# Attention phase: softmax denominators from summed exponentials, half-width value accumulator, per-head-pair output tail, finer layernorm steps, new pool sizes

A Trainium2 kernel in Tile, reviewed for correctness before it was run.

## The reference

~~~python
import numpy as np
import jax
import jax.numpy as jnp
def _softmax(x, axis=-1):
    return jax.nn.softmax(x, axis=axis)
def _gelu(x):
    return jax.nn.gelu(x, approximate=True)
def _silu(x):
    return jax.nn.silu(x)
def _sigmoid(x):
    return jax.nn.sigmoid(x)
def _layernorm(x, axis=-1, eps=1e-05):
    m = jnp.mean(x, axis=axis, keepdims=True)
    v = jnp.var(x, axis=axis, keepdims=True)
    return (x - m) / jnp.sqrt(v + eps)
def _scatter_add(tgt, idx, src, axis=0):
    return tgt.at[idx].add(src)
def _segment_sum(src, seg, n):
    return jax.ops.segment_sum(src, seg, n)
kernel_name = 'mk_seq_preln_d1_jaxref_r2_746ca2'
def setup_inputs(seed: int=0):
    np.random.seed(seed)
    _w = jnp.asarray
    def _L0_attn_setup():
        import jax, jax.numpy as jnp
        import numpy as np
        B, S, E, H = (2, 1024, 512, 16)
        HD = E // H
        LAMBDA_INIT = 0.8
        EPS = 1e-06
        key = jax.random.key(seed)
        ks = jax.random.split(key, 8)
        return {'x': jax.random.normal(ks[0], (B, S, E), dtype=jnp.float32), 'w_qkv': jax.random.normal(ks[1], (E, 3 * E), dtype=jnp.float32) * E ** (-0.5), 'wo': jax.random.normal(ks[2], (E, E), dtype=jnp.float32) * E ** (-0.5), 'lambda_q1': jax.random.normal(ks[3], (HD,), dtype=jnp.float32) * 0.1, 'lambda_q2': jax.random.normal(ks[4], (HD,), dtype=jnp.float32) * 0.1, 'lambda_k1': jax.random.normal(ks[5], (HD,), dtype=jnp.float32) * 0.1, 'lambda_k2': jax.random.normal(ks[6], (HD,), dtype=jnp.float32) * 0.1, 'norm_w': jnp.ones((H, HD), dtype=jnp.float32)}
    _L0_attn_in = _L0_attn_setup()
    def _L0_ffn_setup():
        import jax, jax.numpy as jnp
        import numpy as np
        def _bitlinear(x, w_latent):
            scale = jax.lax.stop_gradient(jnp.clip(jnp.mean(jnp.abs(w_latent), axis=1, keepdims=True), 1e-05, None))
            tern = jnp.clip(jnp.round(w_latent / scale), -1.0, 1.0)
            w = w_latent + jax.lax.stop_gradient(tern - w_latent)
            return x @ (w * scale).T
        key = jax.random.key(seed)
        ks = jax.random.split(key, 6)
        dim, hidden, rank = (512, 2048, 16)
        B, S = (4, 2048)
        x = jax.random.normal(ks[0], (B, S, dim), dtype=jnp.float32)
        w_fc = 0.02 * jax.random.normal(ks[1], (hidden, dim), dtype=jnp.float32)
        w_proj = 0.02 * jax.random.normal(ks[2], (dim, hidden), dtype=jnp.float32)
        u = 0.02 * jax.random.normal(ks[3], (hidden, rank), dtype=jnp.float32)
        v = 0.02 * jax.random.normal(ks[4], (rank, dim), dtype=jnp.float32)
        fast_b = jax.random.normal(ks[5], (rank, rank), dtype=jnp.float32)
        gate = jnp.float32(0.05)
        return {'x': x, 'fast_b': fast_b, 'w_fc': w_fc, 'w_proj': w_proj, 'u': u, 'v': v, 'gate': gate}
    _L0_ffn_in = _L0_ffn_setup()
    _d = {'L0_attn_x': _L0_attn_in['x'], 'L0_attn_w_qkv': _L0_attn_in['w_qkv'], 'L0_attn_wo': _L0_attn_in['wo'], 'L0_attn_lambda_q1': _L0_attn_in['lambda_q1'], 'L0_attn_lambda_q2': _L0_attn_in['lambda_q2'], 'L0_attn_lambda_k1': _L0_attn_in['lambda_k1'], 'L0_attn_lambda_k2': _L0_attn_in['lambda_k2'], 'L0_attn_norm_w': _L0_attn_in['norm_w'], 'L0_ffn_fast_b': _L0_ffn_in['fast_b'], 'L0_ffn_w_fc': _L0_ffn_in['w_fc'], 'L0_ffn_w_proj': _L0_ffn_in['w_proj'], 'L0_ffn_u': _L0_ffn_in['u'], 'L0_ffn_v': _L0_ffn_in['v'], 'L0_ffn_gate': _L0_ffn_in['gate']}
    _x0 = _d['L0_attn_x']
    _d['L0_attn_x'] = jax.random.normal(jax.random.fold_in(jax.random.key(seed), 1), (8, 1024, 512), dtype=_x0.dtype)
    del _x0
    return _d
def reference(L0_attn_x, L0_attn_w_qkv, L0_attn_wo, L0_attn_lambda_q1, L0_attn_lambda_q2, L0_attn_lambda_k1, L0_attn_lambda_k2, L0_attn_norm_w, L0_ffn_fast_b, L0_ffn_w_fc, L0_ffn_w_proj, L0_ffn_u, L0_ffn_v, L0_ffn_gate):
    def _L0_attn_ref(x, w_qkv, wo, lambda_q1, lambda_q2, lambda_k1, lambda_k2, norm_w):
        import jax, jax.numpy as jnp
        import numpy as np
        B, S, E, H = (2, 1024, 512, 16)
        HD = E // H
        LAMBDA_INIT = 0.8
        EPS = 1e-06
        b, s, e = x.shape
        qkv = x @ w_qkv
        q, k, v = jnp.split(qkv, 3, axis=-1)
        def to_heads(t):
            return t.reshape(b, s, H, HD).transpose(0, 2, 1, 3)
        q, k, v = (to_heads(q), to_heads(k), to_heads(v))
        q1, q2 = jnp.split(q, 2, axis=-1)
        k1, k2 = jnp.split(k, 2, axis=-1)
        scale = 1.0 / jnp.sqrt(jnp.asarray(HD, dtype=x.dtype))
        a1 = jax.nn.softmax(jnp.einsum('bhsd,bhtd->bhst', q1, k1) * scale, axis=-1)
        a2 = jax.nn.softmax(jnp.einsum('bhsd,bhtd->bhst', q2, k2) * scale, axis=-1)
        lam = jnp.exp(jnp.dot(lambda_q1, lambda_k1)) - jnp.exp(jnp.dot(lambda_q2, lambda_k2)) + LAMBDA_INIT
        a = a1 - lam * a2
        out = jnp.einsum('bhst,bhtd->bhsd', a, v)
        rms = jnp.sqrt(jnp.mean(out * out, axis=-1, keepdims=True) + EPS)
        out_n = out / rms * norm_w[None, :, None, :] * (1.0 - LAMBDA_INIT)
        out_cat = out_n.reshape(b, H * s, HD)
        out_final = out_cat.transpose(0, 2, 1).reshape(b, s, e)
        return out_final @ wo
    def _L0_ffn_ref(x, fast_b, w_fc, w_proj, u, v, gate):
        import jax, jax.numpy as jnp
        import numpy as np
        def _bitlinear(x, w_latent):
            scale = jax.lax.stop_gradient(jnp.clip(jnp.mean(jnp.abs(w_latent), axis=1, keepdims=True), 1e-05, None))
            tern = jnp.clip(jnp.round(w_latent / scale), -1.0, 1.0)
            w = w_latent + jax.lax.stop_gradient(tern - w_latent)
            return x @ (w * scale).T
        h = _bitlinear(x, w_fc) + gate * (x @ v.T @ fast_b.T @ u.T)
        r = jnp.maximum(h, 0.0)
        return _bitlinear(r * r, w_proj)
    x = L0_attn_x
    x = x + _L0_attn_ref(_layernorm(x, axis=-1), L0_attn_w_qkv, L0_attn_wo, L0_attn_lambda_q1, L0_attn_lambda_q2, L0_attn_lambda_k1, L0_attn_lambda_k2, L0_attn_norm_w)
    x = x + _L0_ffn_ref(_layernorm(x, axis=-1), L0_ffn_fast_b, L0_ffn_w_fc, L0_ffn_w_proj, L0_ffn_u, L0_ffn_v, L0_ffn_gate)
    return x
_drawn_inputs = setup_inputs
def setup_inputs(seed=0):
    import zlib
    import numpy as np
    out = dict(_drawn_inputs(seed))
    spreads = {'L0_attn_norm_w': (1.0, 0.2)}
    factors = {'L0_attn_lambda_q1': 2.892,
     'L0_attn_lambda_k1': 5.667,
     'L0_attn_lambda_k2': 3.179,
     'L0_ffn_fast_b': 8.0,
     'L0_ffn_u': 8.0,
     'L0_ffn_v': 8.0}
    for name, (base, spread) in spreads.items():
        noise = np.random.default_rng([zlib.crc32(name.encode()), seed]).standard_normal(out[name].shape)
        drawn = base * np.exp(spread * noise) if base else spread * noise
        out[name] = jnp.asarray(drawn.astype(out[name].dtype))
    for name, factor in factors.items():
        out[name] = (out[name] * factor).astype(out[name].dtype)
    return out
~~~

## The kernel before

This version passed the check below.

~~~python
from contextlib import ExitStack
import concourse.bass as bass
import concourse.tile as tile
from concourse import mybir
from concourse.masks import make_identity
from concourse._compat import with_exitstack
F32 = mybir.dt.float32
F32R = mybir.dt.float32r
AF = mybir.ActivationFunctionType
ALU = mybir.AluOpType
AX = mybir.AxisListType
ET = mybir.EngineType
PSUM = bass.MemoryType.PSUM
DRAM = bass.MemoryType.DRAM
P = 128
LN_EPS = 1e-5
RMS_EPS = 1e-6
LAMBDA_INIT = 0.8
@with_exitstack
def attention_phase(ctx, tc, consts, x, w_qkv, wo, lq1, lq2, lk1, lk2, norm_w, x1_dram, dpool):
    nc = tc.nc
    B, S, E = x.shape
    H, HD = norm_w.shape
    KC = E // P
    NS = S // P
    NHP = H // 2
    HS = S // 2
    SCALE = float(HD) ** -0.5
    ident, neg_half = consts
    wpool = ctx.enter_context(tc.tile_pool(name="a_w", bufs=1))
    wqk = wpool.tile([P, KC, 2 * E], F32, name="wqk")
    wv = wpool.tile([P, KC, E], F32, name="wv")
    wo_sb = wpool.tile([P, KC, E], F32, name="wo_sb")
    nw = wpool.tile([P, NHP, 2, 2, HD], F32, name="nw")
    nlam = wpool.tile([P, 1], F32, name="nlam")
    ones = wpool.tile([P, HD], F32, name="ones")
    nc.gpsimd.memset(ones, 1.0)
    one2 = wpool.tile([P, P], F32R, name="one2")
    nms = [wpool.tile([P, HS], F32R, name=f"nms{i}") for i in range(3)]
    for t in (one2, *nms):
        nc.gpsimd.memset(t.bitcast(F32), 0.0)
    for sm in range(2):
        nc.gpsimd.memset(one2[64 * sm : 64 * sm + 2, :].bitcast(F32), 1.0)
    wsrc = w_qkv.rearrange("(kc p) n -> p kc n", p=P)
    nc.sync.dma_start(wqk, wsrc[:, :, : 2 * E])
    with tc.tile_pool(name="a_stage", bufs=1) as stage:
        lam_in = stage.tile([P, 4, HD], F32, name="lam_in")
        for i, src in enumerate((lq1, lq2, lk1, lk2)):
            nc.sync.dma_start(lam_in[:, i, :], src.partition_broadcast(P))
        lam_pr = stage.tile([P, 2, HD], F32, name="lam_pr")
        nc.vector.tensor_mul(lam_pr, lam_in[:, 0:2, :], lam_in[:, 2:4, :])
        lam_s = stage.tile([P, 2], F32, name="lam_s")
        nc.vector.tensor_reduce(lam_s, lam_pr, AX.X, ALU.add)
        lam_e = stage.tile([P, 2], F32, name="lam_e")
        nc.scalar.activation(lam_e, lam_s, AF.Exp)
        nc.vector.tensor_sub(nlam, lam_e[:, 1:2], lam_e[:, 0:1])
        nc.vector.tensor_scalar_add(nlam, nlam, -LAMBDA_INIT)
        nw_in = stage.tile([P, NHP, 2, HD], F32, name="nw_in")
        nc.sync.dma_start(
            nw_in.rearrange("p a h d -> p (a h d)"),
            norm_w.rearrange("h d -> (h d)").partition_broadcast(P),
        )
        for sh in range(2):
            nc.vector.tensor_scalar_mul(nw[:, :, :, sh, :], nw_in, 1.0 - LAMBDA_INIT)
    nc.sync.dma_start(wv, wsrc[:, :, 2 * E :])
    nc.sync.dma_start(wo_sb, wo.rearrange("(kc p) n -> p kc n", p=P))
    p_x = ctx.enter_context(tc.tile_pool(name="a_x", bufs=2))
    p_hT = ctx.enter_context(tc.tile_pool(name="a_hT", bufs=1))
    p_v = ctx.enter_context(tc.tile_pool(name="a_v", bufs=2))
    p_pc = ctx.enter_context(tc.tile_pool(name="a_pc", bufs=3))
    p_tk = ctx.enter_context(tc.tile_pool(name="a_tk", bufs=4))
    p_tq = ctx.enter_context(tc.tile_pool(name="a_tq", bufs=5))
    p_e = ctx.enter_context(tc.tile_pool(name="a_e", bufs=6))
    p_o = ctx.enter_context(tc.tile_pool(name="a_o", bufs=2))
    p_s = ctx.enter_context(tc.tile_pool(name="a_s", bufs=4))
    p_y = ctx.enter_context(tc.tile_pool(name="a_y", bufs=1))
    ps_mx = ctx.enter_context(tc.tile_pool(name="a_ps_mx", bufs=3, space=PSUM))
    ps_1 = ctx.enter_context(tc.tile_pool(name="a_ps_1", bufs=4, space=PSUM))
    ps_acc = ctx.enter_context(tc.tile_pool(name="a_ps_acc", bufs=1, space=PSUM))
    hT_of, v_of, qk_of, og_of = {}, {}, {}, {}
    def one_bank():
        return ps_1.tile([P, 512], F32, tag="one", name="one")
    def begin_batch(b):
        hT_of[b] = p_hT.tile([P, KC, S], F32, tag="hT", name="hT")
        v_of[b] = p_v.tile([P, NS, E], F32, tag="v", name="v")
        qk_of[b] = dpool.tile([2, E, 4, S], F32, tag="qk", name="qk", bufs=2)
    def norm_tile(b, t):
        xs = p_x.tile([P, E], F32, tag="x", name="xs")
        nc.sync.dma_start(xs, x[b, t * P : (t + 1) * P])
        bs = p_s.tile([P, 6], F32, tag="bs", name="bs")
        mv = p_s.tile([P, 2], F32, tag="mv", name="mv")
        nc.vector.bn_stats(bs, xs)
        nc.vector.bn_aggr(mv, bs)
        rs = p_s.tile([P, 1], F32, tag="rs", name="rs")
        nc.gpsimd.tensor_scalar(rs, mv[:, 1:2], LN_EPS, 1.0, ALU.add, ALU.mult)
        nc.gpsimd.tensor_tensor(rs, rs, neg_half[:, 0:1], ALU.pow)
        nc.vector.tensor_scalar(xs, xs, mv[:, 0:1], rs, ALU.subtract, ALU.mult)
        return xs
    def turn_tile(b, t, xs):
        tr = one_bank()
        for kc in range(KC):
            nc.tensor.transpose(tr[:, kc * P : (kc + 1) * P], xs[:, kc * P : (kc + 1) * P], ident)
        return lambda: nc.scalar.copy(
            hT_of[b][:, :, t * P : (t + 1) * P], tr.rearrange("p (k t) -> p k t", k=KC)
        )
    def value_tile(b, c):
        pv = one_bank()
        for kc in range(KC):
            nc.tensor.matmul(
                pv, hT_of[b][:, kc, c * P : (c + 1) * P], wv[:, kc, :],
                start=(kc == 0), stop=(kc == KC - 1),
            )
        return lambda: nc.scalar.copy(v_of[b][:, c, :], pv)
    def project(b, which, blk, half):
        ps = one_bank()
        c0 = which * E + blk * P
        tok = slice(half * HS, half * HS + HS)
        for kc in range(KC):
            nc.tensor.matmul(
                ps, wqk[:, kc, c0 : c0 + P], hT_of[b][:, kc, tok],
                start=(kc == 0), stop=(kc == KC - 1),
            )
        def post():
            by = SCALE if which == 0 else 1.0
            pc = p_pc.tile([P, 2, HS], F32R, tag="pc", name="pc")
            nc.scalar.activation(pc[:, 0, :], ps, AF.Copy, scale=by)
            nc.vector.scalar_tensor_tensor(
                pc[:, 1, :], ps, by, pc[:, 0, :].bitcast(F32), ALU.mult, ALU.subtract
            )
            dst = qk_of[b][which, blk * P : (blk + 1) * P, :, tok]
            for i in range(2):
                four = dst[:, i::2, :] if which == 0 else dst[:, 2 * i : 2 * i + 2, :]
                nc.sync.dma_start(four, pc.bitcast(F32))
        return post
    tk_of, tq_of = {}, {}
    def stack(b, which, h):
        return qk_of[b][which, h * HD : (h + 1) * HD].rearrange("r i t -> (r i) t")
    def load_keys(g):
        tk_of[g] = p_tk.tile([P, S], F32R, tag="tk", name="tk")
        nc.sync.dma_start(tk_of[g].bitcast(F32), stack(g // H, 1, g % H))
    def load_queries(u):
        b, h = divmod(u // 2, H)
        cols = slice((u % 2) * HS, (u % 2) * HS + HS)
        tq_of[u] = p_tq.tile([P, HS], F32R, tag="tq", name="tq")
        nc.sync.dma_start(tq_of[u].bitcast(F32), stack(b, 0, h)[:, cols])
    nm_of, mt_of = {}, {}
    def max_scores(u, i):
        c, kh = divmod(i, 2)
        if i == 0:
            nm_of[u] = p_s.tile([P, 2, 2, 4], F32, tag="nm", name="nm", bufs=2)
        mx = [ps_mx.tile([P, 512], F32, tag="mx", name="mx") for _ in range(2)]
        for sm in range(2):
            rows = slice(64 * sm, 64 * sm + 64)
            nc.tensor.matmul(
                mx[sm], tq_of[u][rows, c * P : (c + 1) * P],
                tk_of[u // 2][rows, kh * 512 : kh * 512 + 512], start=True, stop=True,
            )
        def post():
            for sm in range(2):
                nc.vector.tensor_reduce(
                    nm_of[u][:, kh, sm, c : c + 1], mx[sm], AX.X, ALU.max, negate=True
                )
            if i == 7:
                nm = nm_of[u]
                nc.vector.tensor_tensor(nm[:, 0], nm[:, 0], nm[:, 1], ALU.min)
        return post
    def max_turn(u):
        nm = nm_of.pop(u)
        tr = one_bank()
        nc.tensor.transpose(tr[0:8, 0:P], nm[:, 0].rearrange("p s c -> p (s c)"), ident)
        def post():
            mt = p_s.tile([8, 2, P], F32R, tag="mt", name="mt", bufs=2)
            nc.vector.tensor_copy(mt[:, 0, :], tr[0:8, 0:P])
            nc.vector.tensor_sub(mt[:, 1, :], tr[0:8, 0:P], mt[:, 0, :].bitcast(F32))
            md = dpool.tile([2, 4, 2, P], F32, tag="md", name="md", bufs=4)
            nc.sync.dma_start(md.rearrange("s c a t -> (s c) a t"), mt.bitcast(F32))
            for sm in range(2):
                nc.sync.dma_start(
                    nms[u % 3][64 * sm : 64 * sm + 2].bitcast(F32)
                    .rearrange("a (c t) -> a c t", c=4),
                    md[sm].rearrange("c a t -> a c t"),
                )
        return post
    e_of, acc_of, avs_of = {}, {}, {}
    def exp_scores(u, kc):
        e = p_e.tile([P, 2, HS], F32, tag="e", name="e")
        st = [one_bank() for _ in range(2)]
        for w, m, cols in (
            (one2, nms[u % 3], slice(0, P)),
            (tk_of[u // 2], tq_of[u], slice(kc * P, (kc + 1) * P)),
        ):
            for sm in range(2):
                rows = slice(64 * sm, 64 * sm + 64)
                nc.tensor.matmul(
                    st[sm], w[rows, cols], m[rows, :], start=(w is one2), stop=(w is not one2)
                )
        for sm in range(2):
            nc.scalar.activation(e[:, sm, :], st[sm], AF.Exp)
        e_of[u, kc] = e
    def values(u, kc):
        b, h = divmod(u // 2, H)
        if kc == 0:
            acc_of[u] = ps_acc.tile([P, HS], F32, tag="acc", name="acc")
        acc, e = acc_of[u], e_of.pop((u, kc))
        v = v_of[b][:, kc, h * HD : (h + 1) * HD]
        for g, (w, sm) in enumerate(((v, 0), (v, 1), (ones, 0), (ones, 1))):
            nc.tensor.matmul(
                acc[32 * g : 32 * g + 32, :], w, e[:, sm, :],
                start=(kc == 0), stop=(kc == NS - 1),
            )
    def evict(u):
        avs = p_s.tile([P, HS], F32, tag="avs", name="avs", bufs=2)
        nc.scalar.copy(avs, acc_of.pop(u))
        avs_of[u] = avs
    def heads_out(u):
        avs = avs_of.pop(u)
        to = one_bank()
        for c in range(4):
            nc.tensor.transpose(to[:, c * P : (c + 1) * P], avs[:, c * P : (c + 1) * P], ident)
        def post():
            parts = to.rearrange("p (c s d) -> p c s d", c=4, s=4)
            rc = p_s.tile([P, 4, 2, 1], F32, tag="rc", name="rc")
            nc.vector.reciprocal(rc, parts[:, :, 2:4, 0:1])
            nc.vector.tensor_scalar_mul(rc[:, :, 1, :], rc[:, :, 1, :], nlam)
            o12 = p_s.tile([P, 4, 2, HD], F32, tag="o12", name="o12", bufs=2)
            nc.vector.tensor_mul(o12, parts[:, :, 0:2, :], rc.to_broadcast([P, 4, 2, HD]))
            n = u // 4
            if u % 8 == 0:
                og_of[n // 2] = p_o.tile([P, 2, 4, P], F32, tag="og", name="og")
            col = (u % 4) * HD
            nc.gpsimd.tensor_add(
                og_of[n // 2][:, n % 2, :, col : col + HD], o12[:, :, 0, :], o12[:, :, 1, :]
            )
        return post
    def rms_norm(m):
        og = og_of[m]
        flat = og.rearrange("p n c r -> p (n c r)")
        sq = p_y.tile([P, 2 * 4 * P], F32, tag="sq", name="sq")
        nc.gpsimd.tensor_mul(sq, flat, flat)
        ss = p_s.tile([P, 32], F32, tag="ss", name="ss")
        nc.vector.tensor_reduce(ss, sq.rearrange("p (g d) -> p g d", d=HD), AX.X, ALU.add)
        nc.gpsimd.tensor_scalar(ss, ss, 1.0 / HD, RMS_EPS, ALU.mult, ALU.add)
        nc.gpsimd.tensor_tensor(ss, ss, neg_half, ALU.pow)
        og_g = flat.rearrange("p (g d) -> p g d", d=HD)
        nc.gpsimd.tensor_mul(
            og_g, og_g, ss.rearrange("p (g o) -> p g o", o=1).to_broadcast([P, 32, HD])
        )
        for i in range(2):
            hp = (2 * m + i) % NHP
            nc.gpsimd.tensor_mul(
                og[:, i], og[:, i],
                nw[:, hp : hp + 1].rearrange("p a h s d -> p a (h s d)").to_broadcast([P, 4, P]),
            )
    def output_rows(n):
        b, hp = divmod(n, NHP)
        xr = p_y.tile([P, E], F32, tag="xr", name="xr")
        rows = x[b].rearrange("(d r) e -> r d e", d=HD)
        for r in range(4):
            nc.sync.dma_start(xr[32 * r : 32 * r + 32, :], rows[4 * hp + r])
        py = one_bank()
        for c in range(KC):
            nc.tensor.matmul(
                py, og_of[n // 2][:, n % 2, c, :], wo_sb[:, c, :],
                start=(c == 0), stop=(c == KC - 1),
            )
        def post():
            y = p_y.tile([P, E], F32, tag="y", name="y")
            nc.vector.tensor_add(y, py, xr)
            nc.sync.dma_start(x1_dram[n], y)
        return post
    def prepare(b):
        tiles = {}
        def norm(t):
            tiles[t] = norm_tile(b, t)
        def turn(t):
            return turn_tile(b, t, tiles.pop(t))
        def turn_and_norm(t):
            post = turn(t)
            if t + 2 < NS:
                norm(t + 2)
            return post
        def start():
            begin_batch(b)
            norm(0)
            norm(1)
        steps = [start]
        steps += [lambda t=t: turn_and_norm(t) for t in range(NS)]
        for blk in range(E // P):
            for which in range(2):
                for half in range(2):
                    steps.append(lambda w=which, k=blk, f=half: project(b, w, k, f))
            steps += [lambda c=c: value_tile(b, c) for c in (2 * blk, 2 * blk + 1)]
        return steps
    AHEAD = 16
    NU = B * H * 2
    def whole(step):
        post = step()
        if post:
            post()
    for step in prepare(0):
        whole(step)
    load_keys(0)
    load_queries(0)
    fill, due = [], []
    done = None
    with tc.manual_schedule(engines={ET.PE, ET.Activation, ET.DVE, ET.Pool}):
        for s in range(-AHEAD, NS * NU + 8, 2):
            u, kc = divmod(s, NS)
            um, im = divmod(s + AHEAD, NS)
            if done is not None:
                evict(done)
                done = None
            if um < NU:
                if im == 0 and um + 1 < NU:
                    if um % 2 == 1:
                        load_keys(um // 2 + 1)
                    load_queries(um + 1)
                max_scores(um, im)()
            if 0 <= u < NU:
                if u % (2 * H) == 0 and kc == 0:
                    fill = prepare(u // (2 * H) + 1) if u + 2 * H < NU else []
                exp_scores(u, kc)
                exp_scores(u, kc + 1)
            reduce = max_scores(um, im + 1) if um < NU else None
            if im == 0 and 0 < um <= NU:
                whole(lambda: max_turn(um - 1))
            if kc == 4 and u >= 1:
                whole(lambda: heads_out(u - 1))
                if u % 8 == 0:
                    m = u // 8 - 1
                    due += [lambda m=m: rms_norm(m), lambda: None]
                    due += [lambda n=2 * m + i: output_rows(n) for i in range(2)]
            if reduce:
                reduce()
            post = None
            if kc == 6 and due:
                post = due.pop(0)()
            elif fill and kc in (2, 6):
                post = fill.pop(0)()
            if 2 <= s < NS * NU + 2:
                uv, kv = divmod(s - 2, NS)
                values(uv, kv)
                values(uv, kv + 1)
                if kv == NS - 2:
                    done = uv
            if post:
                post()
        for step in due:
            whole(step)
@with_exitstack
def ffn_phase(ctx, tc, consts, x1_dram, fast_b, w_fc, w_proj, u, v, gate, out):
    nc = tc.nc
    B, S, E = out.shape
    HID, R = u.shape
    KC = E // P
    NJ = HID // P
    NB = HID // 512
    ident, neg_half = consts
    wpool = ctx.enter_context(tc.tile_pool(name="f_w", bufs=1))
    wfc = wpool.tile([P, KC, HID], F32R, name="wfc")
    wpr = wpool.tile([P, NJ, E], F32R, name="wpr")
    us = wpool.tile([P, HID], F32R, name="us")
    m1h = wpool.tile([P, KC, P], F32R, name="m1h")
    m1l = wpool.tile([P, KC, P], F32R, name="m1l")
    s_fc = wpool.tile([P, NJ], F32, name="s_fc")
    s_pr = wpool.tile([P, E], F32, name="s_pr")
    ts = [wpool.tile([P, 512], F32R, name=f"ts{i}") for i in range(2)]
    for t in (*ts, m1h, m1l):
        nc.gpsimd.memset(t.bitcast(F32), 0.0)
    ps_y = ctx.enter_context(tc.tile_pool(name="f_ps_y", bufs=4, space=PSUM))
    ps_f = ctx.enter_context(tc.tile_pool(name="f_ps_f", bufs=2, space=PSUM))
    ps_t = ctx.enter_context(tc.tile_pool(name="f_ps_t", bufs=2, space=PSUM))
    p_x = ctx.enter_context(tc.tile_pool(name="f_x", bufs=2))
    p_h = ctx.enter_context(tc.tile_pool(name="f_h", bufs=2))
    p_hT = ctx.enter_context(tc.tile_pool(name="f_hT", bufs=2))
    p_r = ctx.enter_context(tc.tile_pool(name="f_r", bufs=3))
    p_s = ctx.enter_context(tc.tile_pool(name="f_s", bufs=2))
    p_o = ctx.enter_context(tc.tile_pool(name="f_o", bufs=3))
    def split(hi, lo, src):
        nc.scalar.copy(hi, src)
        nc.vector.tensor_sub(lo, src, hi.bitcast(F32))
    def ternary(pool, w, width, scale):
        sc = pool.tile([P, 2], F32, tag="sc", name="sc")
        nc.vector.tensor_reduce(scale, w, AX.X, ALU.add, apply_absolute_value=True)
        nc.vector.tensor_scalar(scale, scale, 1.0 / width, 1e-5, ALU.mult, ALU.max)
        nc.vector.tensor_scalar_mul(sc[:, 0:1], scale, 0.5)
        nc.vector.tensor_scalar_mul(sc[:, 1:2], scale, -0.5)
        t = pool.tile([P, width], F32, tag="t", name="t")
        nc.vector.tensor_scalar(t, w, sc[:, 1:2], None, ALU.is_lt)
        nc.vector.scalar_tensor_tensor(t, w, sc[:, 0:1], t, ALU.is_gt, ALU.subtract)
        return t
    with (
        tc.tile_pool(name="f_const", bufs=1) as const,
        tc.tile_pool(name="f_stage", bufs=2) as stage,
    ):
        fb_sb = const.tile([R, R], F32, name="fb_sb")
        nc.sync.dma_start(fb_sb, fast_b)
        v_sb = const.tile([R, E], F32, name="v_sb")
        nc.sync.dma_start(v_sb, v)
        g_sb = const.tile([P, 1], F32, name="g_sb")
        nc.sync.dma_start(g_sb, gate.partition_broadcast(P))
        u_sb = const.tile([P, NJ, R], F32, name="u_sb")
        nc.sync.dma_start(u_sb, u.rearrange("(j p) r -> p j r", p=P))
        for j in range(NJ):
            w = stage.tile([P, E], F32, tag="wf", name="wf")
            nc.sync.dma_start(w, w_fc[j * P : (j + 1) * P, :])
            t = ternary(stage, w, E, s_fc[:, j : j + 1])
            tr = ps_t.tile([P, KC, P], F32, tag="tr", name="tr")
            for kc in range(KC):
                nc.tensor.transpose(tr[:, kc, :], t[:, kc * P : (kc + 1) * P], ident)
            nc.scalar.copy(wfc[:, :, j * P : (j + 1) * P], tr)
        rs_fc = const.tile([P, NJ], F32, name="rs_fc")
        nc.vector.reciprocal(rs_fc, s_fc)
        nc.vector.tensor_scalar_mul(rs_fc, rs_fc, g_sb)
        nc.vector.tensor_mul(
            u_sb, u_sb, rs_fc.rearrange("p (j o) -> p j o", o=1).to_broadcast([P, NJ, R])
        )
        uh = const.tile([P, NJ, R], F32R, name="uh")
        nc.vector.tensor_copy(uh, u_sb)
        ur = const.tile([P, NJ, P], F32, name="ur")
        nc.gpsimd.memset(ur, 0.0)
        for i in range(2):
            nc.vector.tensor_copy(ur[:, :, 32 * i : 32 * i + R], uh.bitcast(F32))
            nc.vector.tensor_sub(ur[:, :, 32 * i + R : 32 * i + 2 * R], u_sb, uh.bitcast(F32))
        for jj in range(NJ // 4):
            tr = ps_t.tile([P, 4, P], F32, tag="tr", name="tr")
            for a in range(4):
                nc.tensor.transpose(tr[:, a, :], ur[:, 4 * jj + a, :], ident)
            nc.scalar.copy(us[:, jj * 512 : (jj + 1) * 512], tr.rearrange("p a h -> p (a h)"))
        fbT = const.tile([R, R], F32, name="fbT")
        pf = ps_t.tile([P, 512], F32, tag="tr", name="pf")
        nc.tensor.matmul(pf[0:R, 0:R], fb_sb, ident[0:R, 0:R], start=True, stop=True)
        nc.vector.tensor_copy(fbT, pf[0:R, 0:R])
        pm = ps_t.tile([P, KC, R], F32, tag="tr", name="pm")
        for kc in range(KC):
            nc.tensor.matmul(
                pm[:, kc, :], v_sb[:, kc * P : (kc + 1) * P], fbT, start=True, stop=True
            )
        m1 = const.tile([P, KC, 4, R], F32, name="m1")
        for i in range(4):
            nc.vector.tensor_copy(m1[:, :, i, :], pm)
        m1f = m1.rearrange("p k a r -> p k (a r)")
        nc.vector.tensor_copy(m1h[:, :, 0 : 4 * R], m1f)
        nc.vector.tensor_sub(m1l[:, :, 0 : 4 * R], m1f, m1h[:, :, 0 : 4 * R].bitcast(F32))
    with tc.tile_pool(name="f_stage2", bufs=2) as stage:
        sc4 = stage.tile([P, KC], F32, name="sc4")
        for i in range(KC):
            w = stage.tile([P, HID], F32, tag="wp", name="wp")
            nc.sync.dma_start(w, w_proj[i * P : (i + 1) * P, :])
            t = ternary(stage, w, HID, sc4[:, i : i + 1])
            for jj in range(NJ // 4):
                tr = ps_t.tile([P, 4, P], F32, tag="tr", name="tr")
                for a in range(4):
                    j = 4 * jj + a
                    nc.tensor.transpose(tr[:, a, :], t[:, j * P : (j + 1) * P], ident)
                nc.scalar.copy(wpr[:, 4 * jj : 4 * jj + 4, i * P : (i + 1) * P], tr)
            scb = stage.tile([P, P], F32, tag="scb", name="scb")
            nc.vector.tensor_copy(scb, sc4[:, i : i + 1].to_broadcast([P, P]))
            pb = ps_t.tile([P, 512], F32, tag="tr", name="pb")
            nc.tensor.matmul(pb[:, 0:P], scb, ident, start=True, stop=True)
            nc.scalar.copy(s_pr[:, i * P : (i + 1) * P], pb[:, 0:P])
    NG = B * S // 512
    x_of, hT_of, ts_of = {}, {}, {}
    def norm(g):
        xs = p_x.tile([P, 4, E], F32, tag="x", name="xs")
        nc.sync.dma_start(xs, x1_dram[4 * g : 4 * g + 4].rearrange("n p e -> p n e"))
        hTh = p_hT.tile([P, KC, 512], F32R, tag="hTh", name="hTh")
        hTl = p_hT.tile([P, KC, 512], F32R, tag="hTl", name="hTl")
        mv = p_s.tile([P, 4, 2], F32, tag="mv", name="mv")
        for i in range(4):
            bs = p_s.tile([P, 6], F32, tag="bs", name="bs")
            nc.vector.bn_stats(bs, xs[:, i, :])
            nc.vector.bn_aggr(mv[:, i, :], bs)
        rs = p_s.tile([P, 4], F32, tag="rs", name="rs")
        nc.gpsimd.tensor_scalar(rs, mv[:, :, 1], LN_EPS, 1.0, ALU.add, ALU.mult)
        nc.gpsimd.tensor_tensor(rs, rs, neg_half[:, 0:4], ALU.pow)
        for i in range(4):
            h = p_h.tile([P, E], F32, tag="h", name="h")
            nc.vector.tensor_scalar(
                h, xs[:, i, :], mv[:, i, 0:1], rs[:, i : i + 1], ALU.subtract, ALU.mult
            )
            tr = ps_t.tile([P, KC, P], F32, tag="tr", name="tr")
            for kc in range(KC):
                nc.tensor.transpose(tr[:, kc, :], h[:, kc * P : (kc + 1) * P], ident)
            cols = slice(i * P, (i + 1) * P)
            split(hTh[:, :, cols], hTl[:, :, cols], tr)
        x_of[g], hT_of[g] = xs, (hTh, hTl)
    def low_rank(g):
        pt = ps_t.tile([P, 512], F32, tag="tr", name="pt")
        n = 0
        for kc in range(KC):
            for m in (m1h, m1l):
                for hT in hT_of[g]:
                    nc.tensor.matmul(
                        pt, m[:, kc, :], hT[:, kc, :], start=(n == 0), stop=(n == 4 * KC - 1)
                    )
                    n += 1
        t = ts[g % 2]
        nc.scalar.copy(t[0:32, :], pt[0:32, :])
        th = p_r.tile([64, 512], F32R, tag="th", name="th")
        nc.scalar.copy(th[32:64, :], pt[32:64, :])
        nc.vector.tensor_sub(t[32:64, :], pt[32:64, :], th[32:64, :].bitcast(F32))
        ts_of[g] = t
    def hidden(g, j):
        pf = ps_f.tile([P, 512], F32, tag="f", name="pf")
        cols = slice(j * P, (j + 1) * P)
        for kc in range(KC):
            for i, hT in enumerate(hT_of[g]):
                nc.tensor.matmul(
                    pf, wfc[:, kc, cols], hT[:, kc, :], start=(kc == 0 and i == 0), stop=False
                )
        nc.tensor.matmul(pf, us[:, cols], ts_of[g], start=False, stop=True)
        r = p_r.tile([P, 512], F32, tag="r", name="r")
        nc.scalar.activation(r, pf, AF.Relu, scale=s_fc[:, j : j + 1])
        r2 = p_r.tile([P, 512], F32, tag="r2", name="r2")
        nc.gpsimd.tensor_mul(r2, r, r)
        r2h = p_r.tile([P, 512], F32R, tag="r2h", name="r2h")
        r2l = p_r.tile([P, 512], F32R, tag="r2l", name="r2l")
        nc.vector.tensor_copy(r2h, r2)
        nc.vector.tensor_sub(r2l, r2, r2h.bitcast(F32))
        return r2h, r2l
    def contract(ys, j, r2s):
        for i in range(4):
            for k, r2 in enumerate(r2s):
                nc.tensor.matmul(
                    ys[i], r2[:, i * P : (i + 1) * P], wpr[:, j, :],
                    start=(j == 0 and k == 0), stop=(j == NJ - 1 and k == 1),
                )
    norm(0)
    low_rank(0)
    for g in range(NG):
        ys = [ps_y.tile([P, E], F32, tag="y", name="y") for _ in range(4)]
        pending = []
        for j in range(NJ):
            pending.append((j, hidden(g, j)))
            if len(pending) > 2:
                contract(ys, *pending.pop(0))
            if j == NJ // 2 and g + 1 < NG:
                norm(g + 1)
        if g + 1 < NG:
            low_rank(g + 1)
        for p in pending:
            contract(ys, *p)
        xs = x_of.pop(g)
        for i in range(4):
            b, hp = divmod(4 * g + i, 8)
            o = p_o.tile([P, E], F32, tag="o", name="o")
            nc.vector.tensor_mul(o, ys[i], s_pr)
            nc.gpsimd.tensor_add(o, o, xs[:, i, :])
            rows = out[b].rearrange("(d r) e -> r d e", d=32)
            for r in range(4):
                nc.gpsimd.dma_start(rows[4 * hp + r], o[32 * r : 32 * r + 32, :])
@with_exitstack
def block_kernel(
    ctx: ExitStack, tc: tile.TileContext, x, w_qkv, wo, lq1, lq2, lk1, lk2, norm_w,
    fast_b, w_fc, w_proj, u, v, gate, out,
):
    nc = tc.nc
    B, S, E = x.shape
    cpool = ctx.enter_context(tc.tile_pool(name="consts", bufs=1))
    dpool = ctx.enter_context(tc.tile_pool(name="scratch", bufs=1, space=DRAM))
    ident = cpool.tile([P, P], F32, name="ident")
    make_identity(nc, ident)
    neg_half = cpool.tile([P, 32], F32, name="neg_half")
    nc.gpsimd.memset(neg_half, -0.5)
    consts = (ident, neg_half)
    x1_dram = dpool.tile([B * S // P, P, E], F32, name="x1_dram")
    attention_phase(tc, consts, x, w_qkv, wo, lq1, lq2, lk1, lk2, norm_w, x1_dram, dpool)
    ffn_phase(tc, consts, x1_dram, fast_b, w_fc, w_proj, u, v, gate, out)
_INS = [
    "L0_attn_x", "L0_attn_w_qkv", "L0_attn_wo", "L0_attn_lambda_q1", "L0_attn_lambda_q2",
    "L0_attn_lambda_k1", "L0_attn_lambda_k2", "L0_attn_norm_w", "L0_ffn_fast_b",
    "L0_ffn_w_fc", "L0_ffn_w_proj", "L0_ffn_u", "L0_ffn_v", "L0_ffn_gate",
]
def kernel(**inputs):
    import numpy as np
    import concourse.bacc as bacc
    from concourse.bass_utils import run_bass_kernel_spmd
    nc = bacc.Bacc("TRN2", target_bir_lowering=False, num_devices=1)
    arrays, args = {}, []
    for name in _INS:
        a = np.ascontiguousarray(inputs[name])
        arrays[f"in_{name}"] = a
        args.append(
            nc.dram_tensor(f"in_{name}", a.shape, mybir.dt.from_np(a.dtype), kind="ExternalInput").ap()
        )
    out = nc.dram_tensor("out_0", arrays["in_L0_attn_x"].shape, F32, kind="ExternalOutput").ap()
    with tile.TileContext(nc) as tc:
        block_kernel(tc, *args, out)
    r = run_bass_kernel_spmd(nc, [arrays], core_ids=[0])
    return r.results[0]["out_0"]
~~~

## The change

The change takes the softmax denominators off the per-key-tile matmuls. GpSimd adds the exponential tiles of a unit together, VectorE folds the last two halves, and one group of four ones-matmuls per unit yields the row sums. The four column quadrants in the value accumulator now hold two query halves for each of the two softmaxes, so each value matmul streams 256 columns. RMS norm and the output projection run per group of four units, layernorm statistics run one step ahead of their use, and pool depths are rebalanced to fit SBUF.

~~~diff
--- before.py
+++ after.py
@@ -63,16 +63,17 @@
         for sh in range(2):
             nc.vector.tensor_scalar_mul(nw[:, :, :, sh, :], nw_in, 1.0 - LAMBDA_INIT)
     nc.sync.dma_start(wv, wsrc[:, :, 2 * E :])
     nc.sync.dma_start(wo_sb, wo.rearrange("(kc p) n -> p kc n", p=P))
-    p_x = ctx.enter_context(tc.tile_pool(name="a_x", bufs=2))
+    p_x = ctx.enter_context(tc.tile_pool(name="a_x", bufs=3))
     p_hT = ctx.enter_context(tc.tile_pool(name="a_hT", bufs=1))
     p_v = ctx.enter_context(tc.tile_pool(name="a_v", bufs=2))
-    p_pc = ctx.enter_context(tc.tile_pool(name="a_pc", bufs=3))
-    p_tk = ctx.enter_context(tc.tile_pool(name="a_tk", bufs=4))
+    p_pc = ctx.enter_context(tc.tile_pool(name="a_pc", bufs=2))
+    p_tk = ctx.enter_context(tc.tile_pool(name="a_tk", bufs=3))
     p_tq = ctx.enter_context(tc.tile_pool(name="a_tq", bufs=5))
-    p_e = ctx.enter_context(tc.tile_pool(name="a_e", bufs=6))
-    p_o = ctx.enter_context(tc.tile_pool(name="a_o", bufs=2))
+    p_e = ctx.enter_context(tc.tile_pool(name="a_e", bufs=5))
+    p_es = ctx.enter_context(tc.tile_pool(name="a_es", bufs=2))
+    p_o = ctx.enter_context(tc.tile_pool(name="a_o", bufs=3))
     p_s = ctx.enter_context(tc.tile_pool(name="a_s", bufs=4))
     p_y = ctx.enter_context(tc.tile_pool(name="a_y", bufs=1))
     ps_mx = ctx.enter_context(tc.tile_pool(name="a_ps_mx", bufs=3, space=PSUM))
     ps_1 = ctx.enter_context(tc.tile_pool(name="a_ps_1", bufs=4, space=PSUM))
@@ -83,9 +84,9 @@
     def begin_batch(b):
         hT_of[b] = p_hT.tile([P, KC, S], F32, tag="hT", name="hT")
         v_of[b] = p_v.tile([P, NS, E], F32, tag="v", name="v")
         qk_of[b] = dpool.tile([2, E, 4, S], F32, tag="qk", name="qk", bufs=2)
-    def norm_tile(b, t):
+    def norm_stats(b, t):
         xs = p_x.tile([P, E], F32, tag="x", name="xs")
         nc.sync.dma_start(xs, x[b, t * P : (t + 1) * P])
         bs = p_s.tile([P, 6], F32, tag="bs", name="bs")
         mv = p_s.tile([P, 2], F32, tag="mv", name="mv")
@@ -93,8 +94,10 @@
         nc.vector.bn_aggr(mv, bs)
         rs = p_s.tile([P, 1], F32, tag="rs", name="rs")
         nc.gpsimd.tensor_scalar(rs, mv[:, 1:2], LN_EPS, 1.0, ALU.add, ALU.mult)
         nc.gpsimd.tensor_tensor(rs, rs, neg_half[:, 0:1], ALU.pow)
+        return xs, mv, rs
+    def norm_apply(xs, mv, rs):
         nc.vector.tensor_scalar(xs, xs, mv[:, 0:1], rs, ALU.subtract, ALU.mult)
         return xs
     def turn_tile(b, t, xs):
         tr = one_bank()
@@ -180,11 +183,13 @@
                     .rearrange("a (c t) -> a c t", c=4),
                     md[sm].rearrange("c a t -> a c t"),
                 )
         return post
-    e_of, acc_of, avs_of = {}, {}, {}
+    e_of, es_of, acc_of, avs_of = {}, {}, {}, {}
     def exp_scores(u, kc):
-        e = p_e.tile([P, 2, HS], F32, tag="e", name="e")
+        if kc % 2 == 0:
+            e_of[u, kc // 2] = p_e.tile([P, 2, 2, HS], F32, tag="e", name="e")
+        e = e_of[u, kc // 2]
         st = [one_bank() for _ in range(2)]
         for w, m, cols in (
             (one2, nms[u % 3], slice(0, P)),
             (tk_of[u // 2], tq_of[u], slice(kc * P, (kc + 1) * P)),
@@ -194,64 +199,94 @@
                 nc.tensor.matmul(
                     st[sm], w[rows, cols], m[rows, :], start=(w is one2), stop=(w is not one2)
                 )
         for sm in range(2):
-            nc.scalar.activation(e[:, sm, :], st[sm], AF.Exp)
-        e_of[u, kc] = e
+            nc.scalar.activation(e[:, kc % 2, sm, :], st[sm], AF.Exp)
+    def add_up(u, kc):
+        e = e_of[u, kc // 2]
+        if kc == 2:
+            es_of[u] = p_es.tile([P, 2, 2, HS], F32, tag="es", name="es")
+            nc.gpsimd.tensor_add(es_of[u], e_of[u, 0], e)
+        elif kc > 2:
+            nc.gpsimd.tensor_add(es_of[u], es_of[u], e)
+    def quarters(out, w, e, start, stop):
+        for g in range(4):
+            nc.tensor.matmul(
+                out[32 * g : 32 * g + 32, :], w,
+                e[:, g // 2, (g % 2) * (HS // 2) : (g % 2 + 1) * (HS // 2)],
+                start=start, stop=stop,
+            )
     def values(u, kc):
         b, h = divmod(u // 2, H)
         if kc == 0:
-            acc_of[u] = ps_acc.tile([P, HS], F32, tag="acc", name="acc")
-        acc, e = acc_of[u], e_of.pop((u, kc))
-        v = v_of[b][:, kc, h * HD : (h + 1) * HD]
-        for g, (w, sm) in enumerate(((v, 0), (v, 1), (ones, 0), (ones, 1))):
-            nc.tensor.matmul(
-                acc[32 * g : 32 * g + 32, :], w, e[:, sm, :],
-                start=(kc == 0), stop=(kc == NS - 1),
-            )
+            acc_of[u] = ps_acc.tile([P, HS // 2], F32, tag="acc", name="acc")
+        quarters(
+            acc_of[u], v_of[b][:, kc, h * HD : (h + 1) * HD], e_of[u, kc // 2][:, kc % 2],
+            kc == 0, kc == NS - 1,
+        )
     def evict(u):
-        avs = p_s.tile([P, HS], F32, tag="avs", name="avs", bufs=2)
-        nc.scalar.copy(avs, acc_of.pop(u))
-        avs_of[u] = avs
+        avs_of[u] = p_s.tile([P, 2, HS // 2], F32, tag="avs", name="avs", bufs=3)
+        nc.scalar.copy(avs_of[u][:, 0, :], acc_of.pop(u))
+    def fold(u):
+        es = es_of[u]
+        nc.vector.tensor_add(es[:, 0], es[:, 0], es[:, 1])
+    def sums(u):
+        ps = one_bank()
+        quarters(ps[:, 0 : HS // 2], ones, es_of.pop(u)[:, 0], True, True)
+        return lambda: nc.scalar.copy(avs_of[u][:, 1, :], ps[:, 0 : HS // 2])
     def heads_out(u):
         avs = avs_of.pop(u)
         to = one_bank()
-        for c in range(4):
-            nc.tensor.transpose(to[:, c * P : (c + 1) * P], avs[:, c * P : (c + 1) * P], ident)
+        for i in range(2):
+            for c in range(2):
+                nc.tensor.transpose(
+                    to[:, (2 * i + c) * P : (2 * i + c + 1) * P],
+                    avs[:, i, c * P : (c + 1) * P], ident,
+                )
         def post():
-            parts = to.rearrange("p (c s d) -> p c s d", c=4, s=4)
-            rc = p_s.tile([P, 4, 2, 1], F32, tag="rc", name="rc")
-            nc.vector.reciprocal(rc, parts[:, :, 2:4, 0:1])
-            nc.vector.tensor_scalar_mul(rc[:, :, 1, :], rc[:, :, 1, :], nlam)
-            o12 = p_s.tile([P, 4, 2, HD], F32, tag="o12", name="o12", bufs=2)
-            nc.vector.tensor_mul(o12, parts[:, :, 0:2, :], rc.to_broadcast([P, 4, 2, HD]))
+            parts = to.rearrange("p (i c s a d) -> p i s c a d", i=2, c=2, s=2, a=2)
+            rc = p_s.tile([P, 2, 2, 2], F32, tag="rc", name="rc")
+            for sm in range(2):
+                nc.vector.reciprocal(rc[:, sm], parts[:, 1, sm, :, :, 0])
+            nc.vector.tensor_scalar_mul(rc[:, 1], rc[:, 1], nlam)
+            o12 = p_s.tile([P, 2, 2, 2, HD], F32, tag="o12", name="o12", bufs=2)
+            for sm in range(2):
+                nc.vector.tensor_mul(
+                    o12[:, sm], parts[:, 0, sm],
+                    rc[:, sm].rearrange("p c (a o) -> p c a o", o=1)
+                    .to_broadcast([P, 2, 2, HD]),
+                )
             n = u // 4
-            if u % 8 == 0:
-                og_of[n // 2] = p_o.tile([P, 2, 4, P], F32, tag="og", name="og")
+            if u % 4 == 0:
+                og_of[n] = p_o.tile([P, 4, P], F32, tag="og", name="og")
             col = (u % 4) * HD
+            og = og_of[n][:, :, col : col + HD]
             nc.gpsimd.tensor_add(
-                og_of[n // 2][:, n % 2, :, col : col + HD], o12[:, :, 0, :], o12[:, :, 1, :]
+                og.rearrange("p (a c) d -> p c a d", a=2), o12[:, 0], o12[:, 1]
             )
         return post
-    def rms_norm(m):
-        og = og_of[m]
-        flat = og.rearrange("p n c r -> p (n c r)")
-        sq = p_y.tile([P, 2 * 4 * P], F32, tag="sq", name="sq")
-        nc.gpsimd.tensor_mul(sq, flat, flat)
-        ss = p_s.tile([P, 32], F32, tag="ss", name="ss")
-        nc.vector.tensor_reduce(ss, sq.rearrange("p (g d) -> p g d", d=HD), AX.X, ALU.add)
+    sq_of, ss_of = {}, {}
+    def rms_squares(n):
+        sq_of[n] = p_y.tile([P, 4, P], F32, tag="sq", name="sq")
+        nc.gpsimd.tensor_mul(sq_of[n], og_of[n], og_of[n])
+    def rms_sums(n):
+        ss_of[n] = p_s.tile([P, 16], F32, tag="ss", name="ss")
+        nc.vector.tensor_reduce(
+            ss_of[n], sq_of.pop(n).rearrange("p c (g d) -> p (c g) d", d=HD), AX.X, ALU.add
+        )
+    def rms_apply(n):
+        og, ss = og_of[n], ss_of.pop(n)
         nc.gpsimd.tensor_scalar(ss, ss, 1.0 / HD, RMS_EPS, ALU.mult, ALU.add)
-        nc.gpsimd.tensor_tensor(ss, ss, neg_half, ALU.pow)
-        og_g = flat.rearrange("p (g d) -> p g d", d=HD)
+        nc.gpsimd.tensor_tensor(ss, ss, neg_half[:, 0:16], ALU.pow)
+        og_g = og.rearrange("p c (g d) -> p (c g) d", d=HD)
         nc.gpsimd.tensor_mul(
-            og_g, og_g, ss.rearrange("p (g o) -> p g o", o=1).to_broadcast([P, 32, HD])
-        )
-        for i in range(2):
-            hp = (2 * m + i) % NHP
-            nc.gpsimd.tensor_mul(
-                og[:, i], og[:, i],
-                nw[:, hp : hp + 1].rearrange("p a h s d -> p a (h s d)").to_broadcast([P, 4, P]),
-            )
+            og_g, og_g, ss.rearrange("p (g o) -> p g o", o=1).to_broadcast([P, 16, HD])
+        )
+        hp = n % NHP
+        nc.gpsimd.tensor_mul(
+            og, og,
+            nw[:, hp : hp + 1].rearrange("p a h s d -> p a (h s d)").to_broadcast([P, 4, P]),
+        )
     def output_rows(n):
         b, hp = divmod(n, NHP)
         xr = p_y.tile([P, E], F32, tag="xr", name="xr")
         rows = x[b].rearrange("(d r) e -> r d e", d=HD)
@@ -259,33 +294,29 @@
             nc.sync.dma_start(xr[32 * r : 32 * r + 32, :], rows[4 * hp + r])
         py = one_bank()
         for c in range(KC):
             nc.tensor.matmul(
-                py, og_of[n // 2][:, n % 2, c, :], wo_sb[:, c, :],
+                py, og_of[n][:, c, :], wo_sb[:, c, :],
                 start=(c == 0), stop=(c == KC - 1),
             )
         def post():
             y = p_y.tile([P, E], F32, tag="y", name="y")
             nc.vector.tensor_add(y, py, xr)
             nc.sync.dma_start(x1_dram[n], y)
         return post
     def prepare(b):
-        tiles = {}
-        def norm(t):
-            tiles[t] = norm_tile(b, t)
-        def turn(t):
-            return turn_tile(b, t, tiles.pop(t))
-        def turn_and_norm(t):
-            post = turn(t)
-            if t + 2 < NS:
-                norm(t + 2)
-            return post
+        stats, tiles = {}, {}
         def start():
             begin_batch(b)
-            norm(0)
-            norm(1)
-        steps = [start]
-        steps += [lambda t=t: turn_and_norm(t) for t in range(NS)]
+            stats[0] = norm_stats(b, 0)
+        def advance(t):
+            post = turn_tile(b, t, tiles.pop(t)) if t >= 0 else None
+            if t + 1 < NS:
+                tiles[t + 1] = norm_apply(*stats.pop(t + 1))
+            if t + 2 < NS:
+                stats[t + 2] = norm_stats(b, t + 2)
+            return post
+        steps = [start] + [lambda t=t: advance(t) for t in range(-1, NS)]
         for blk in range(E // P):
             for which in range(2):
                 for half in range(2):
                     steps.append(lambda w=which, k=blk, f=half: project(b, w, k, f))
@@ -303,9 +334,9 @@
     load_queries(0)
     fill, due = [], []
     done = None
     with tc.manual_schedule(engines={ET.PE, ET.Activation, ET.DVE, ET.Pool}):
-        for s in range(-AHEAD, NS * NU + 8, 2):
+        for s in range(-AHEAD, NS * (NU + 2) + 2, 2):
             u, kc = divmod(s, NS)
             um, im = divmod(s + AHEAD, NS)
             if done is not None:
                 evict(done)
@@ -315,37 +346,46 @@
                     if um % 2 == 1:
                         load_keys(um // 2 + 1)
                     load_queries(um + 1)
                 max_scores(um, im)()
+            if kc == 2 and 1 <= u <= NU:
+                fold(u - 1)
             if 0 <= u < NU:
                 if u % (2 * H) == 0 and kc == 0:
                     fill = prepare(u // (2 * H) + 1) if u + 2 * H < NU else []
                 exp_scores(u, kc)
                 exp_scores(u, kc + 1)
+                add_up(u, kc)
             reduce = max_scores(um, im + 1) if um < NU else None
-            if im == 0 and 0 < um <= NU:
-                whole(lambda: max_turn(um - 1))
-            if kc == 4 and u >= 1:
-                whole(lambda: heads_out(u - 1))
-                if u % 8 == 0:
-                    m = u // 8 - 1
-                    due += [lambda m=m: rms_norm(m), lambda: None]
-                    due += [lambda n=2 * m + i: output_rows(n) for i in range(2)]
+            post = None
+            if kc == 0:
+                if 0 < um <= NU:
+                    whole(lambda: max_turn(um - 1))
+                if 2 <= u <= NU + 1:
+                    whole(lambda: heads_out(u - 2))
+                    if u % 4 == 1:
+                        n = u // 4 - 1
+                        rms_squares(n)
+                        due += [lambda n=n: rms_sums(n), lambda n=n: rms_apply(n)]
+                        due += [lambda n=n: output_rows(n)]
+            if kc == 4 and 1 <= u <= NU:
+                post = sums(u - 1)
             if reduce:
                 reduce()
-            post = None
-            if kc == 6 and due:
-                post = due.pop(0)()
-            elif fill and kc in (2, 6):
-                post = fill.pop(0)()
+            after = None
+            if kc == 4 and due:
+                after = due.pop(0)()
+            elif fill and (kc == 6 or kc == 2 and u % 4 == 2):
+                after = fill.pop(0)()
             if 2 <= s < NS * NU + 2:
                 uv, kv = divmod(s - 2, NS)
                 values(uv, kv)
                 values(uv, kv + 1)
                 if kv == NS - 2:
                     done = uv
-            if post:
-                post()
+            for step in (post, after):
+                if step:
+                    step()
         for step in due:
             whole(step)
 @with_exitstack
 def ffn_phase(ctx, tc, consts, x1_dram, fast_b, w_fc, w_proj, u, v, gate, out):
~~~

## The check

The check is the build for the chip, then a run in the instruction-level simulator with its race detector on. The run must end, and the outputs must be finite and agree with the reference within bounds. The ways it can end:

A. it passes
B. a data race: two accesses to the same memory (SBUF, PSUM or DRAM) that nothing orders, a PSUM bank conflict among them
C. a semaphore race: a wait that different increments can meet, or an increment or clear that is not ordered with a wait and can change what the wait sees
D. deadlock or hang: instructions wait on each other for ever, whether the build finds the cycle, the simulator stops, or the run times out
E. NaN or inf turns up in an output or on the way
F. wrong values: finite, but they differ from the reference by more than the check allows
G. a read of memory that was never written or still holds another tile's data, or an access out of bounds
H. the build refuses the kernel: no space, an operand or instruction that the hardware rules do not allow, or a check of the builder such as low-precision accumulation
I. the chip stops the program with an error

## The review, before the run

With AHEAD = 16, `um = u + 2` and `im = kc`. Four engines issue in program order, so a deadlock needs a slot whose old tile still has an accessor traced after the new tile's first write.

**SBUF space (least trusted).** Bytes per partition:

| Pool | Bytes |
|---|---|
| consts | 640 |
| a_w | 43680 |
| a_x | 6144 |
| a_hT | 16384 |
| a_v | 32768 |
| a_pc | 8192 |
| a_tk | 12288 |
| a_tq | 10240 |
| a_e | 5×8192 = 40960 |
| a_es | 16384 |
| a_o | 6144 |
| a_s | about 11136 |
| a_y | 6144 |

The sum is about 211104. The Trainium skill's SBUF page gives about 208 KiB usable, so roughly 1.9 KB remains. The unchanged FFN peak is about 208900 and already built. It fits unless hidden allocations are larger than expected.

**PSUM.** 3 + 4 + 1 = 8 banks; the 1 KiB `acc` still takes one.

**`e`, 5 slots, one per step.** It is read by `add_up` in its own step (the first of a unit one step later) and by `values` one step later. Reuse comes five steps later. Safe.

**`es`, 2 slots.** First written at (u,2), folded at (u+1,2), read by `sums` at (u+1,4). Its slot is rewritten at (u+2,2) at the earliest. Safe.

**`tk`, now 3.** Tile g loads at u = 2g−3 and is last read at u = 2g+1. Tile g+3 loads at u = 2g+3. Safe.

**`x`, 3.** `advance(t)` holds t, t+1 and t+2; t−1 was transposed a step earlier. `mv` and `rs` have at most two live of four. Safe.

**`pc`, 2.** The readers are two DMAs traced right after the writes. Safe.

**`one`, 4.** The exp, `max_turn` and `heads_out` tiles close at once. At kc = 4, `sums` and `output_rows` are both open: two of four, both closed in the same step. Safe.

**`acc`, 1.** The last values of u fall at (u+1,0). `evict` leads step (u+1,2), before `values(u+1,0)`. Safe.

**`avs`.** Half 0 comes from `evict` at (u+1,2), half 1 from the `sums` post at (u+1,4). `heads_out` reads at (u+2,0), so both halves are written.

**`og`, 3.** First write at outer u = 4n+2, last read at 4n+7; reuse at 4n+14. `n = u // 4 - 1` at u = 4n+5 selects the completed group.

**Accumulation bits.** `quarters` puts each group in its own 32-partition quadrant, with start at kc 0 and stop at kc 7. All 128×256 elements are written before any read, also in `ps[:, 0 : HS // 2]`.

**Layout.** Row 32g+d has g = 2·sm + a, and query = 256a + 128c + p. `"p (i c s a d) -> p i s c a d"` decodes this. `og` is written through `"p (a c) d -> p c a d"`, giving chunk 2a+c as before. `rc` is indexed [sm, c, a] and `nlam` scales only sm = 1. `nw` is indexed with `hp = n % NHP`, as before.

**Denominator.** `add_up` sums four pairs and `fold` adds the even/odd halves, so all eight key tiles count once. The ones-matmul sums partitions. All is fp32, and the row max is still subtracted.

**Fill budget.** 1 + 9 + 24 = 34 steps. There are 32 slots at kc 6 plus 8 at kc 2, and all 34 are used by relative u = 26. The next batch's first loads come at u = 29.

**`due`.** Three entries per four units, drained one per unit.

**Tail.** `range(-AHEAD, NS * (NU + 2) + 2, 2)` ends at s = 2064. `evict(255)` and `fold(255)` run at (256,2), `sums(255)` at (256,4), `heads_out(255)` and `rms_squares(63)` at (257,0), `rms_sums(63)` at (257,4). The final loop runs `rms_apply(63)` and `output_rows(63)`.

**Operands.** At most three free dimensions; GpSimd touches only SBUF; `reciprocal` and `tensor_mul` take one PSUM input.

**Ordering.** All new edges run through Tile tiles and nothing is hand-synchronised. Dictionaries that keep old tiles are not new (`tk_of`, `v_of`).

Chances: A 86%, B 1%, C 1%, D 3%, E 0.5%, F 2%, G 1%, H 5%, I 0.5%.

Forecast: A.

## The result

The version passed the check. It also gave the right result on a Trainium2 chip.

## An earlier try

An earlier version of this change read memory that it had not written, or went out of bounds:

~~~text
RuntimeError: Attempt to read data for sbuf tensor v_765 (id: 90) accessed memory that's uninitialized
~~~

From that version to this one:

~~~diff
--- before.py
+++ after.py
@@ -364,17 +364,17 @@
                     whole(lambda: heads_out(u - 2))
                     if u % 4 == 1:
                         n = u // 4 - 1
-                        due += [lambda n=n: rms_squares(n), lambda n=n: rms_sums(n)]
-                        due += [lambda n=n: rms_apply(n), lambda: None]
+                        rms_squares(n)
+                        due += [lambda n=n: rms_sums(n), lambda n=n: rms_apply(n)]
                         due += [lambda n=n: output_rows(n)]
             if kc == 4 and 1 <= u <= NU:
                 post = sums(u - 1)
             if reduce:
                 reduce()
             after = None
-            if kc in (2, 4) and due:
+            if kc == 4 and due:
                 after = due.pop(0)()
-            elif fill and (kc == 6 or kc == 2 and len(fill) % 4 == 0):
+            elif fill and (kc == 6 or kc == 2 and u % 4 == 2):
                 after = fill.pop(0)()
             if 2 <= s < NS * NU + 2:
                 uv, kv = divmod(s - 2, NS)
~~~

## Why

**Background work finishes before its batch is read.** `prepare` makes 1 + 9 + 24 = 34 steps, and the last is `value_tile(b, 7)`. At the next batch boundary, `fill = prepare(u // (2 * H) + 1) if u + 2 * H < NU else []` replaces the list, so leftover steps vanish silently.

The slots come from `elif fill and (kc == 6 or kc == 2 and u % 4 == 2):`. By relative u = 26 that gives 27 pops at kc 6 and 7 at kc 2, which is 34. `if kc == 4 and due:` never competes, because it owns another kc.

**The earlier try decides this.** It drained `due` at `kc in (2, 4)` and gave `fill` kc 2 only when `len(fill) % 4 == 0`. `due` took five entries per four units, so from u = 5 on it held kc 2 at u % 4 = 1, 2 and 3.

In the first batch the list goes 34, 33, 32. At u = 2 it takes one extra pop, and it stands at 28 after u = 4. At u = 5 a length of 28 meets the modulus, but `due` has the slot. At each later u divisible by 4 the length is 33 − u, which is 1 mod 4, so kc 2 never fires again.

One step is left after u = 31: `value_tile(1, 7)`. Chunk 7 of that `v` tile is never written, and `values` reads it. The message names an uninitialised `v` tensor, as the count predicts.

The new `fill` condition alone would not be enough. With three `due` entries still drained at kc 2 and 4, the third would take kc 2 at u % 4 = 2, the very slot now given to `fill`. A later batch would then get 32 pops for 34 steps (not run).

**The tail.** `range(-AHEAD, NS * (NU + 2) + 2, 2)` reaches (257, 4). `heads_out(255)` and `rms_squares(63)` run at (257, 0). `for step in due:` runs the last two steps. The former bound would stop at (256, 6) and leave `x1_dram[63]` unwritten (not run).

**Denominators.** `add_up` is called with even kc only. kc = 2 adds pairs 0 and 1, and kc = 4 and 6 add the others. `fold(u - 1)` at kc 2 comes after the last add, and `sums(u - 1)` at kc 4 comes after the fold. Without the fold, half of the key tiles would be missing from the denominator (not run).

**Single accumulator bank.** `evict(done)` opens step (u+1, 2), before `values(u+1, 0)` in the same step, so one `acc` buffer is enough. `quarters` puts each group in its own 32-partition quadrant. The Trainium skill's PSUM page says groups in different quadrants of one bank are independent.

**Layout.** Row 32g + d has g = 2·sm + a. `"p (i c s a d) -> p i s c a d"` and `"p (a c) d -> p c a d"` restore chunk 2a + c. Exchanging a and c would give finite wrong values (not run).

**SBUF.** The review's count leaves about 1.9 KB. The build shows that it fits, not the exact margin.

**Not settled.** The message does not name the chunk or batch; those come from counting. No run isolates either half of the repair, or the pool depths.

## On a chip

A simulator pass alone would leave open whether silicon agrees on PSUM bank sharing between engines and on the four quadrant accumulations; on the latter the Trainium skill's PSUM page says bit mistakes give wrong numbers without an error. Here the result states that this version also gave the right result on a Trainium2 chip. Speed is not shown.

## The review in hindsight

The forecast was right. The step that decided it was "There are 32 slots at kc 6 plus 8 at kc 2, and all 34 are used by relative u = 26." The earlier try failed on exactly that budget, and the same count applied to its conditions leaves one step over in the first batch.

The review also noted "`due`. Three entries per four units, drained one per unit." Together the two lines cover the competition for slots, although it did not say outright that `due` and `fill` now use different kc values.

It gave the least trust to SBUF space and put its largest failing chance on H. The space sum held. The fill budget, where the earlier try broke, got three short sentences, and the review did not mention that leftover steps would be dropped without a sign when `fill` is assigned again. That is a matter of ranking; the count itself was correct.

## What to carry to other kernels

When background steps are fed into the slots of a pipelined loop, count the slots left after every higher-priority list has taken its own, over one whole period, and compare with the number of steps. Look at what happens to leftovers: a list that is reassigned drops them silently, and the fault can appear far away, as a read of unwritten memory. Be wary of a slot condition on the list's own length, since the remainder can settle on a value that never fires while another list holds the good slots.
